# A change to a kernel

A Trainium2 kernel in Tile. Each change is traced through the code before it is run; then its result is given, and at the end why.

## The inputs

The reference program's inputs, by name, type and shape:

~~~text
x: float32 [4, 64, 64, 128]
L0_conv_in_proj_w: float32 [512, 128]
L0_conv_conv_w: float32 [256, 1, 3, 3]
L0_conv_conv_b: float32 [256]
L0_conv_x_proj_weight: float32 [4, 40, 256]
L0_conv_dt_projs_weight: float32 [4, 256, 8]
L0_conv_dt_projs_bias: float32 [4, 256]
L0_conv_A_logs: float32 [1024, 16]
L0_conv_Ds: float32 [1024]
L0_conv_out_norm_w: float32 [256]
L0_conv_out_norm_b: float32 [256]
L0_conv_out_proj_w: float32 [128, 256]
L1_conv_w1: float32 [128, 128, 16, 2]
L1_conv_w2: float32 [128, 128, 16, 2]
L1_conv_ff_w0: float32 [128, 512]
L1_conv_ff_b0: float32 [512]
L1_conv_ff_w1: float32 [512, 128]
L1_conv_ff_b1: float32 [128]
L1_conv_ln_g: float32 [128]
L1_conv_ln_b: float32 [128]
L2_conv_key_w: float32 [1, 16, 16, 9, 2]
L2_conv_key_skip_w: float32 [1, 16]
L2_conv_key_skip_b: float32 [16]
L2_conv_query_w: float32 [1, 16, 16, 9, 2]
L2_conv_query_skip_w: float32 [1, 16]
L2_conv_query_skip_b: float32 [16]
L2_conv_value_w: float32 [1, 16, 16, 9, 2]
L2_conv_value_skip_w: float32 [1, 16]
L2_conv_value_skip_b: float32 [16]
L2_conv_proj_w: float32 [16, 1, 32, 17, 2]
L2_conv_proj_skip_w: float32 [16, 1]
L2_conv_proj_skip_b: float32 [1]
L2_conv_norm1_g: float32 [1]
L2_conv_norm1_b: float32 [1]
L2_conv_attn_norm_g: float32 [1]
L2_conv_attn_norm_b: float32 [1]
L2_conv_norm2_g: float32 [1]
L2_conv_norm2_b: float32 [1]
L2_conv_mixer_w1: float32 [1, 1, 32, 17, 2]
L2_conv_mixer_skip_w1: float32 [1, 1]
L2_conv_mixer_skip_b1: float32 [1]
L2_conv_mixer_norm_g1: float32 [1]
L2_conv_mixer_norm_b1: float32 [1]
L2_conv_mixer_w2: float32 [1, 1, 32, 17, 2]
L2_conv_mixer_skip_w2: float32 [1, 1]
L2_conv_mixer_skip_b2: float32 [1]
L2_conv_mixer_norm_g2: float32 [1]
L2_conv_mixer_norm_b2: float32 [1]
L2_conv_mixer_out_g: float32 [1]
L2_conv_mixer_out_b: float32 [1]
L3_conv_qkv_w: float32 [384, 128]
L3_conv_qkv_b: float32 [384]
L3_conv_rpb: float32 [4, 13, 13]
L3_conv_proj_w: float32 [128, 128]
L3_conv_proj_b: float32 [128]
~~~

## The kernel

This version passes the check below. Parts that the changes do not touch are left out, as marked.

~~~python
import itertools
from contextlib import ExitStack
from copy import copy
import numpy as np
import concourse.bass as bass
import concourse.tile as tile
from concourse import mybir
from concourse.masks import make_identity
F32 = mybir.dt.float32
AF = mybir.ActivationFunctionType
ALU = mybir.AluOpType
AX = mybir.AxisListType
PSUM = bass.MemoryType.PSUM
P = 128
Q = 68
NB = 4
NT = 4096
DM = 128
NJ = NT // P
CH = 512
NCH = NT // CH
K4 = 4
WD = 32 * 129 * 16
NS = 16
class Shared:
# ... lines 26 to 36 left out
        self.nc.scalar.activation(r, var, AF.Sqrt, bias=self.eps5[: shape[0]])
        self.nc.vector.reciprocal(r, r)
        return r
    def group_norm(self, src, psum, small, keep=None, tag="gt"):
        nc = self.nc
        st = small.tile([P, NCH, 6], F32, name="gn_st")
        for c in range(NCH):
# ... lines 44 to 47 left out
            if keep is not None:
                nc.scalar.copy(keep[:, c * CH : (c + 1) * CH], ps)
# ... lines 50 to 67 left out
def layer0(sh, A, x_in, x_out, scr):
    tc, nc = sh.tc, sh.nc
    with ExitStack() as ctx:
        pool = lambda name, bufs, **kw: ctx.enter_context(tc.tile_pool(name=name, bufs=bufs, **kw))
        wp = pool("l0w", 1)
        tmp = pool("l0tmp", 2)
        small = pool("l0small", 2)
        ps = pool("l0ps", 1, space=PSUM)
        psx = pool("l0psx", 3, space=PSUM)
        psm = pool("l0psm", 1, space=PSUM)
        psy = pool("l0psy", 1, space=PSUM)
        nc.scalar.preload_act_table_set("natural_log_exp_and_others")
        w_in = wp.tile([P, 4, P], F32, name="w_in")
        nc.sync.dma_start(w_in, A["in_proj"].rearrange("i (m d) -> i m d", d=P))
        cols = wp.tile([P, 14], F32, name="cols")
        nc.sync.dma_start(cols, A["l0_cols"])
        conv_b = cols[:, 0:2]
        Ds = cols[:, 2:10].rearrange("p (k s) -> p k s", k=K4)
# ... lines 86 to 88 left out
        w_x = wp.tile([P, 2, K4, 48], F32, name="w_x")
        nc.sync.dma_start(w_x, A["x_proj"].rearrange("(s p) k c -> p s k c", p=P))
        w_dt = wp.tile([65, K4, 2 * P], F32, name="w_dt")
        nc.vector.memset(w_dt, 0.0)
        nc.sync.dma_start(w_dt[0:8], A["dt_proj"])
        nc.sync.dma_start(w_dt[64:65], A["dt_bias"])
        xds = [wp.tile([65, CH], F32, name=f"xd{n}") for n in range(2)]
        for xd in xds:
            nc.vector.memset(xd, 0.0)
            nc.vector.memset(xd[64:65, :], 1.0)
        def exp_rstd(pool, var, shape, tag):
            r = pool.tile(shape, F32, name=tag)
            nc.scalar.activation(r, var, AF.Ln, bias=sh.eps5[: shape[0]])
            nc.scalar.activation(r, r, AF.Exp, scale=-0.5)
# ... lines 103 to 121 left out
        for s in range(2):
            tap = taps[:, s]
            nc.vector.tensor_tensor(tap, tap, w_in[:, s : s + 1, :].to_broadcast([P, 9, P]), ALU.mult)
        tiles = lambda ap: ap.rearrange("(q p) d -> p q d", p=P)
        def before(b, bank, later):
            st = small.tile([P, NCH, 6], F32, name="gn_st")
            for c in range(NCH):
                yield "l"
                t = tmp.tile([P, 4, DM], F32, name="xs", tag="t2", bufs=4)
                nc.sync.dma_start(t, tiles(x_in(b)[c * CH : (c + 1) * CH, :]))
                yield "m"
                pt = bank("gn_ps")
                for q in range(4):
                    nc.tensor.transpose(pt[:, q * P : (q + 1) * P], t[:, q, :], sh.ident)
                later("dve", lambda c=c, pt=pt: nc.vector.bn_stats(st[:, c, :], pt))
            yield "m"
            s_, o_ = sh.group_scale(st, psm, small, "m", exp_rstd)
            for c in range(NCH):
                yield "l"
                r0, r1 = max(8 * c - 1, 0), min(8 * c + 9, 64)
                j0, j1 = r0 // 2, (r1 + 1) // 2
                t = tmp.tile([P, 6, DM], F32, name="xt", bufs=1)
                nc.sync.dma_start(t[:, 0 : j1 - j0], tiles(x_in(b)[j0 * P : j1 * P, :]))
                xn = tmp.tile([P, 10, 66], F32, name="xn")
                nc.gpsimd.memset(xn[:, :, 0:66:65], 0.0)
                if c == 0:
                    nc.gpsimd.memset(xn[:, 0, :], 0.0)
# ... lines 149 to 155 stand in the diff
                        nc.tensor.transpose(pt[:, (q - j) * P : (q - j + 1) * P], t[:, q - j0, :], sh.ident)
                    a, z = max(r0, 2 * j), min(r1, 2 * e)
                    later(
                        "dve",
# ... lines 160 to 162 left out
                        s_,
# ... lines 164 to 167 left out
                for s in range(2):
                    yield "z"
                    zp = bank("zp")
                    nc.tensor.matmul(zp, lhsT=w_in[:, 2 + s, :], rhs=xn[:, 1:9, 1:65], start=True, stop=True)
                    silu(zp, 0.0, 0.0, scr(f"z{b % 3}")[s, :, c * CH : (c + 1) * CH], later, (0, 0, 1))
                for s in range(2):
                    for t in range(9):
                        yield "c"
                        if t == 0:
                            pm = bank("cv")
# ... lines 178 to 185 left out
                    bias = conv_b[:, s : s + 1], conv_nb[:, s : s + 1]
                    xo = silu(pm, *bias, scr(f"xr{b % 2}")[s, :, c * CH : (c + 1) * CH], later, (0, 1, 2))
                    later("act0", by_columns, xo, scr(f"xw{b % 2}")[s], c, slots=4)
        def silu(v, bias, minus, dst, later, wait):
            e = tmp.tile([P, CH], F32, name="e", tag="t2", bufs=4)
            def product():
                nc.vector.scalar_tensor_tensor(e, v, bias, e, ALU.add, ALU.mult)
                nc.sync.dma_start(dst, e)
            later("act0", nc.scalar.activation, e, v, AF.Exp, scale=-1.0, bias=minus)
            later("act1", nc.scalar.activation, e, e, AF.Ln, bias=1.0, slots=1 + wait[0])
            later("act0" if wait[1] else "act2", nc.scalar.activation, e, e, AF.Exp, scale=-1.0, slots=1 + wait[1])
            later("dve", product, slots=1 + wait[2])
# ... lines 198 to 204 stand in the diff
                yield "l"
                rows = slice(c * CH, (c + 1) * CH)
                y = tmp.tile([P, 4, 2 * P], F32, name="yf", tag="t4", bufs=4)
                nc.sync.dma_start(y, tiles(scr(f"y2{b % 2}")[rows, :]))
                z = tmp.tile([P, 2, CH], F32, name="zf", tag="t4", bufs=4)
                nc.sync.dma_start(z, scr(f"z{b % 3}")[:, :, rows].rearrange("s p t -> p s t"))
# ... lines 211 to 214 left out
                later("act1", nc.scalar.activation, rs, mv[:, :, 1], AF.Ln, bias=sh.eps5)
                yield "n"
                nb = spare("nb")[:, 0:4]
                nc.scalar.activation(nb, rs, AF.Exp, scale=-0.5)
                for q in range(4):
                    later("dve", normed, y[:, q, :], mv[:, q, 0:1], nb[:, q : q + 1])
                yg = tmp.tile([P, 2, CH], F32, name="yg", bufs=2)
                for s in range(2):
                    yield "m"
                    pt = spare("pg")
                    for q in range(4):
                        nc.tensor.transpose(pt[:, q * P : (q + 1) * P], y[:, q, s * P : (s + 1) * P], sh.ident)
                    norm = dict(scale=on_w[:, s : s + 1], bias=on_b[:, s : s + 1])
                    later("act0", nc.scalar.activation, yg[:, s, :], pt, AF.Identity, **norm)
                yield "f"
                xr = tmp.tile([P, 4, DM], F32, name="xr", tag="t2", bufs=4)
                nc.sync.dma_start(xr, tiles(x_in(b)[rows, :]))
                nc.gpsimd.tensor_tensor(yg, yg, z, ALU.mult)
                yield "m"
                op = spare("op").rearrange("p (q d) -> p q d", q=4)
                for q in range(4):
                    for s in range(2):
# ... lines 237 to 243 stand in the diff
            nc.vector.tensor_tensor(xr, xr, op, ALU.add)
            nc.sync.dma_start(tiles(x_out(b)[rows, :]), xr)
        def fetch(b, k, c):
            u = tmp.tile([P, 2, CH], F32, name="u")
            pc = NCH - 1 - c if k >= 2 else c
            nc.sync.dma_start(
                u, scr(f"xw{b % 2}" if k % 2 else f"xr{b % 2}")[:, :, pc * CH : (pc + 1) * CH].rearrange("s p t -> p s t")
# ... lines 251 to 286 stand in the diff
            return Bb
        spare = lambda name: psm.tile([P, CH], F32, name=name, tag="m")
        ring = [0]
        def any_bank(name):
            ring[0] += 1
            return spare(name) if ring[0] % 4 == 0 else psx.tile([P, CH], F32, name=name, tag="x")
        for _ in before(0, any_bank, lambda place, f, *a, slots=1, **kw: f(*a, **kw)):
            pass
# ... lines 295 to 307 stand in the diff
        def transposed():
            nonlocal copied
            todo, copied = copied, None
# ... lines 311 to 324 left out
            if todo is not None:
                products(*todo)
            if pt is not None:
                hT = tmp.tile([P, 4, 2 * P], F32, name="hT")
                copied = G, q, hT
                return lambda: nc.scalar.copy(hT, pt.rearrange("p j s d -> p j (s d)"))
            return lambda: None
        def products(G, q, hT):
            U = G["unit"]
            rev = U["rev"]
            qo = 3 - q if rev else q
            e = qo // 2
            if U["yT"][e] is None:
                U["yT"][e] = psy.tile([P, 2, 2 * P], F32, name=f"yT{e}")
                if U["k"] == 0:
                    for r in range(2):
                        for s in range(2):
                            t0 = (2 * e + r) * P
                            nc.tensor.matmul(
                                U["yT"][e][:, r, s * P : (s + 1) * P],
# ... lines 345 to 351 left out
            for j in range(4):
                jo = 3 - j if rev else j
                nc.tensor.matmul(
                    U["yT"][e][32 * jo : 32 * jo + 32, qo % 2, :],
# ... lines 356 to 362 left out
            if G["g"] == 3 and q % 2:
                y, k = U["y"], U["k"]
                ye = y[:, 2 * e : 2 * e + 2, :]
                if k == 1:
                    nc.scalar.copy(ye, U["yT"][e])
                else:
                    nc.vector.tensor_tensor(ye, ye, U["yT"][e], ALU.add)
                if k == 2:
                    for r in range(2):
                        nc.vector.bn_stats(U["st"][:, 4 * U["pc"] + 2 * e + r, 0, :], y[:, 2 * e + r, :])
                if q == 3:
                    nc.sync.dma_start(U["dst"](k), y)
# ... lines 375 to 381 stand in the diff
            todo.setdefault((slot + slots, place), []).append(lambda: f(*a, **kw))
        def flush(place, at=None):
            for f in todo.pop((slot if at is None else at, place), ()):
                f()
        def flush_all():
            for at in range(slot, slot + 6):
                for place in ("dve", "act0", "act1", "act2"):
                    flush(place, at)
        with tc.manual_schedule(engines=order):
            for i, (b, k, c) in enumerate(units):
                if i % per == 0:
                    ln_st = small.tile([P, NJ, 1, 6], F32, name="ln_st")
                    if b + 1 < NB:
                        sides.insert(0, Side(before(b + 1, spare, later), 17 + 8 * 23, NS * i, 28 * NS))
                rev = k >= 2
                pc = NCH - 1 - c if rev else c
                dst = lambda n, pc=pc, b=b: tiles(scr(f"y2{b % 2}" if n == 2 else f"y{n}")[pc * CH : (pc + 1) * CH, :])
                delta, du = ready
                if c == 0:
                    state = small.tile([P, 2, NS], F32, name="state")
# ... lines 402 to 408 stand in the diff
                    if q == 0:
                        B_now = Bb
                        if g < 3:
                            Bb = broadcast(bd, g + 1)
                        elif i + 1 < len(units):
                            Bb = broadcast(bd_next, 0)
                        h = tmp.tile([P, 2, CH, 4], F32, name="h", bufs=3)
                        G = dict(unit=unit, g=g, h=h, q=0)
# ... lines 417 to 438 stand in the diff
                        nc.sync.dma_start(W, Wd[g, 0 : P * CH].rearrange("(p t a) -> p t a", p=P, a=16))
                    if q == 3:
                        queue.append(G)
                        if c < NCH - 1:
                            nc.sync.dma_start(state[:, :, 4 * g : 4 * g + 4], h[:, :, CH - 1, :])
# ... lines 444 to 455 stand in the diff
                            src = scr("y3").rearrange("(w q r) d -> r w q d", w=64, r=2)
                            for r in range(2):
                                nc.sync.dma_start(y[64 * r : 64 * r + 64], src[r, :, 4 * c : 4 * c + 4, :])
# ... lines 459 to 468 stand in the diff
                        if d.need in ("f", "l") and d.due(slot):
                            if d.need == "l":
                                d.free_at = slot + 3
# ... lines 472 to 478 stand in the diff
                        for d in sides:
                            d.finish(flush_all)
                    if b + 1 < NB:
                        sides = [Side(after(b, ln_st, later, range(NCH)), 8 * 6, NS * (i + 1) + 8, (28 if b + 2 < NB else 22) * NS)]
                elif b == NB - 1 and i % per == 3 * per // 4:
                    done = [NS * (i + 1 + n) + 8 for n in range(NCH)]
                    sides.append(Side(after(b, ln_st, later, range(NCH - 1, -1, -1)), 8 * 6, done[0], 1, done))
            while queue or copied:
                transposed()()
            for d in sides:
                d.finish(flush_all)
class Side:
    def __init__(self, pieces, count, first, slots, loads=()):
        self.pieces, self.count, self.first, self.slots, self.loads = pieces, count, first, slots, list(loads)
        self.done, self.run, self.free_at = 0, 0, first
        self.need = next(pieces)
    @property
    def inside(self):
        return self.need == "c" and self.run % 9 > 0
    def due(self, slot):
        wait = self.need == "l" and self.loads and slot < self.loads[0]
        return not wait and slot >= self.free_at and self.done * self.slots <= (slot - self.first) * self.count
    def step(self):
        if self.need == "l" and self.loads:
            self.loads.pop(0)
        self.done += 1
        self.run = self.run + 1 if self.need == "c" else 0
        self.need = next(self.pieces, None)
# ... lines 507 to 511 left out
def layer1_weights(sh, A, wp):
# ... lines 513 to 525 left out
    w["rows"] = wp.tile([P, 3, P], F32, name="rows1")
    nc.scalar.dma_start(w["rows"], A["l1_rows"].partition_broadcast(P))
# ... lines 528 to 530 left out
def layer1_image(sh, w, pools, x_dram, x_out, x=None):
    nc = sh.nc
    big, tmp, small, ps = pools
    if x is None:
        x = big.tile([P, NJ, DM], F32, name="x1")
        load_image(nc, x, x_dram)
    s_, o_ = sh.group_norm(lambda j: x[:, j, :], ps, small, tag="a")
    o8 = small.tile([P, 1], F32, name="o8")
    nc.vector.tensor_scalar(o8, o_, 8.0, None, ALU.mult)
    hT = big.tile([P, NT], F32, name="hT", bufs=1)
    for axis in range(2):
        if axis == 0:
            xa = x
        else:
            xa = big.tile([P, NJ, DM], F32, name="xa", bufs=1)
# ... lines 546 to 572 stand in the diff
            for q in range(4):
                l0 = 4 * (4 * g + q)
                nc.tensor.transpose(pt[:, q, :], G[:, l0 : l0 + 4].rearrange("p l m c -> p (l m c)"), sh.ident)
            GT = tmp.tile([P, 4, P], F32, name="GT1")
            nc.scalar.copy(GT, pt)
            for q in range(0, 4, 2):
# ... lines 579 to 587 left out
                l0 = 4 * (4 * g + q)
                hv = hT.rearrange("p (h w) -> p h w", w=64)
                if axis == 0:
                    nc.vector.tensor_copy(hv[:, l0 : l0 + 8, :], ph)
                else:
                    hv = hv.rearrange("p h w -> p w h")[:, l0 : l0 + 8, :]
                    nc.vector.tensor_tensor(hv, hv, ph, ALU.add)
    for c in range(NCH):
# ... lines 596 to 621 left out
        xc = x[:, 4 * c : 4 * c + 4, :]
# ... lines 623 to 629 left out
def layer1(sh, A, x_in, x_out, l2w, wt):
    tc, nc = sh.tc, sh.nc
    with ExitStack() as ctx:
# ... lines 633 to 638 left out
        for b in range(NB):
            layer1_image(sh, w, pools, x_in(b), x_out(b), x if b == 0 else None)
            if b == 0:
                setup = pool("l2set", 1)
                later = layer2_weights(sh, A, l2w, setup, pools[3], wt)
        return later
def layer2_weights(sh, A, wp, setup, ps, wt):
# ... lines 646 to 660 left out
    rows = load("rows16", [P, 6, 16], A["l2_rows"].partition_broadcast(P), setup)
# ... lines 662 to 686 left out
    W = setup.tile([Q, 32, 16], F32, name="Wpv")
# ... lines 688 to 713 left out
    tt = nc.vector.tensor_tensor
# ... lines 715 to 739 left out
        self.nc, self.free, self.t, self.first = nc, {}, 0.0, None
# ... lines 741 to 752 left out
        self.free[name] = end
# ... lines 754 to 788 left out
def layer2_image(sh, w, pools, x_in, x_out, scr, wt, parity, beside):
    nc = sh.nc
    big, tmp, small, ps = pools
    T = [P, NJ, DM]
    C4 = [slice(8 * c, 8 * c + 8) for c in range(4)]
    scal = lambda n: w["scal"][:, n : n + 1]
    tt, ts = nc.vector.tensor_tensor, nc.vector.tensor_scalar
# ... lines 796 to 798 left out
    large = lambda name, shape=T: big.tile(shape, F32, name=name, tag="big", bufs=7)
    held = lambda shape, name: ps.tile(shape, F32, name=name, tag=f"held{parity}", bufs=1)
    def token_stats(src):
# ... lines 802 to 813 left out
        tt(d, st[:, :, 1:6:3], pm[:, 0, :].unsqueeze(2).to_broadcast([P, NJ, 2]), ALU.subtract)
# ... lines 815 to 820 left out
    def norm_scale(var, n, name):
        sc = col(name)
        nc.scalar.activation(sc, var, AF.Sqrt, bias=sh.eps5)
# ... lines 824 to 831 left out
    def affine(out, src, sc, sf, c):
        for j in range(8 * c, 8 * c + 8):
            if sf is None:
                nc.scalar.activation(out[:, j, :], src[:, j, :], AF.Copy, scale=sc[:, j : j + 1])
            else:
                nc.scalar.activation(
                    out[:, j, :], src[:, j, :], AF.Identity, scale=sc[:, j : j + 1], bias=sf[:, j : j + 1]
                )
# ... lines 840 to 854 stand in the diff
        def columns(g0):
            S = tmp.tile([P, 4, 2, P], F32, name="S2", bufs=3)
            for e in range(0, 4, 2):
# ... lines 858 to 867 left out
                nc.scalar.copy(S[:, e : e + 2].rearrange("p g q c -> p (g q c)"), pa.rearrange("p g m -> p (g m)"))
# ... lines 869 to 871 left out
        for g0 in range(0, 16, 4):
            S_next = columns(g0 + 4) if g0 < 12 else None
            for u in range(2):
                pb = ps.tile([P, 4, DM], F32, name="pb", tag="b")
                for q in range(2):
                    nc.tensor.matmul(
                        pb,
                        lhsT=w["bd"][64 * u : 64 * u + 64, q, :],
# ... lines 880 to 892 left out
    for c in range(NCH):
        pg = ps.tile([P, CH], F32, name="pg", tag="a")
# ... lines 895 to 898 left out
    s_, o_ = sh.group_scale(gst, ps, small, "a")
# ... lines 900 to 907 left out
    for n, c in enumerate(C4):
        xc = xg[:, c, :]
        tt(xc, xc, so[:, 0:1, :].to_broadcast([P, 8, DM]), ALU.mult)
        tt(xc, xc, so[:, 1:2, :].to_broadcast([P, 8, DM]), ALU.add)
        rows = slice(1024 * n, 1024 * n + 1024)
# ... lines 913 to 920 left out
    for n, v in enumerate((sc, sf)):
        for a in range(2):
            tt(
                M2[:, n, a],
                v.unsqueeze(2).to_broadcast([P, NJ, 2]),
                pick.unsqueeze(1).to_broadcast([P, NJ, 2]),
# ... lines 927 to 945 left out
    U = yield from dft_y(xg)
    Xs = own([P, 32, Q], "Xs", tmp)
    for g in range(8):
        px = ps.tile([64, 4, Q], F32, name="px", tag="b")
# ... lines 950 to 956 stand in the diff
            dc = Xs[0:64, 0, 0:Q:51]
            tt(dc, dc, sfT[:64].to_broadcast([64, 2]), ALU.add)
        if g % 4 == 3:
            nc.sync.dma_start(Xs[64:128, 4 * g - 12 : 4 * g + 4, :], Xs[0:64, 4 * g - 12 : 4 * g + 4, :])
# ... lines 961 to 970 left out
    pG = held([64, 64], "pG")
    n_done = 0
    V_last = None
# ... lines 974 to 987 stand in the diff
        yield False
    pT = ps.tile([P, 5, 64], F32, name="pT", tag="a")
    for n in range(5):
# ... lines 991 to 996 left out
    Z = large("Z2", [P, 4, 16, 64])
    H = [P, 16, 64]
    for n, (t1, t2) in enumerate(((0, 1), (1, 0), (2, 3))):
        Zn, zt = Z[:, n], Z[:, 3]
        nc.gpsimd.tensor_tensor(
            zt, TT[:, t2 : t2 + 1, :].to_broadcast(H), w["W2"][:, n, :].unsqueeze(2).to_broadcast(H), ALU.mult
        )
        tt(Zn, TT[:, t1 : t1 + 1, :].to_broadcast(H), w["W1"][:, n, :].unsqueeze(2).to_broadcast(H), ALU.mult)
        if n == 2:
            tt(Zn, Zn, w["Wb"].unsqueeze(2).to_broadcast(H), ALU.add)
# ... lines 1007 to 1085 left out
    else:
        for g in range(4):
# ... lines 1088 to 1105 left out
            for pz, (_, _, Zn) in zip(pzs, beside):
                nc.scalar.copy(Zn[:, :, 8 * g : 8 * g + 8], pz.rearrange("p r t -> p t r"))
# ... lines 1108 to 1125 left out
    ts(B1, B1, scal(5), scal(6), ALU.add, ALU.mult)
    ts(B1, B1, scal(7), scal(9), ALU.add, ALU.add)
    yield False
    def spectral(src, mix):
# ... lines 1130 to 1146 stand in the diff
        return sp
    m = large("m")
    for c in range(4):
        by_rows(m, z, A2, c, ALU.mult)
# ... lines 1151 to 1193 left out
    for n, c in enumerate(C4):
        rows = slice(1024 * n, 1024 * n + 1024)
# ... lines 1196 to 1202 left out
def layer2(sh, w, wp, x_in, x_out, scr, wt):
    tc, nc = sh.tc, sh.nc
    with ExitStack() as ctx:
        pool = lambda name, bufs, **kw: ctx.enter_context(tc.tile_pool(name=name, bufs=bufs, **kw))
        ps = pool("l2ps", 3, space=PSUM)
# ... lines 1208 to 1213 left out
        tmp, small, big = pool("l2tmp", 1), pool("l2small", 1), pool("l2big", 1)
# ... lines 1215 to 1218 left out
        free = [0, 1]
# ... lines 1220 to 1226 left out
def layer3(sh, A, x_in, out, v_pads):
    tc, nc = sh.tc, sh.nc
    tt = nc.vector.tensor_tensor
    with ExitStack() as ctx:
# ... lines 1231 to 1243 left out
        scale = 32**-0.5
# ... lines 1245 to 1256 left out
        big, tmp, small = pool("l3big", 2), pool("l3tmp", 2), pool("l3small", 4)
# ... lines 1258 to 1261 left out
        def front(b):
            ring = itertools.count()
            def bank(name):
# ... lines 1265 to 1273 left out
            for c in range(NCH):
                pg = bank("pg3")
# ... lines 1276 to 1280 left out
            s_, o_ = sh.group_scale(st, psM, small, "m")
            yield
            for c in range(0, NT, NT // 2):
                xc = xn[:, c : c + NT // 2]
                nc.vector.tensor_scalar(xc, xc, s_, o_, ALU.mult, ALU.add)
            yield
            for c in range(NCH):
                pv = bank("pv3").rearrange("p (q d) -> p q d", q=4)
# ... lines 1289 to 1298 left out
                rows = v_pads[b % 2][3 + 8 * c : 11 + 8 * c, 3:67, :].rearrange("(q r) c d -> r c q d", r=2)
# ... lines 1300 to 1302 left out
            for c in range(NCH):
# ... lines 1304 to 1307 left out
                nc.scalar.activation(
# ... lines 1309 to 1311 left out
                    bias=w["qkv_b"][:, 1:2],
                )
                yield
        def queries(b, by):
            pq = psM.tile([P, CH], F32, name="pq3", tag="m")
            nc.tensor.matmul(
                pq, lhsT=w["qkv"][:, 0:P], rhs=image[b][1][:, by * CH : (by + 1) * CH], start=True, stop=True
            )
            q = tmp.tile([P, 8, 64], F32, name="q3")
            nc.scalar.activation(
# ... lines 1322 to 1324 left out
                bias=qb,
                scale=scale,
            )
            V = tmp.tile([98, 8, 2, P], F32, name="V3", bufs=3)
            for bx in range(8):
                for half in range(2):
                    r0 = 8 * by + 7 * half
# ... lines 1332 to 1340 left out
        def project(b, by, OT):
            pj = psM.tile([P, 4, DM], F32, name="pj3", tag="m")
            for q in range(4):
                nc.tensor.matmul(
                    pj[:, q, :],
                    lhsT=OT[:, 2 * q : 2 * q + 2, :].rearrange("p r c -> p (r c)"),
                    rhs=w["proj"],
                    start=True,
                    stop=True,
                )
            ot = tmp.tile([P, 4, DM], F32, name="ot3")
            tt(ot, pj, w["proj_b"].unsqueeze(1).to_broadcast([P, 4, DM]), ALU.add)
            tt(ot, ot, image[b][0][:, 4 * by : 4 * by + 4, :], ALU.add)
            nc.sync.dma_start(out(b)[by * CH : (by + 1) * CH, :].rearrange("(q p) d -> p q d", p=P), ot)
        engines = {mybir.EngineType.PE, mybir.EngineType.Activation, mybir.EngineType.DVE, mybir.EngineType.Pool}
        units = {}
        later = []
        pieces = iter(())
        with tc.manual_schedule(engines=engines):
            for _ in front(0):
                pass
            rows = {0: queries(0, 0)}
            for s in range(NU + 6):
# ... lines 1364 to 1379 left out
                if s < NU:
                    q, V = rows[s // 4]
# ... lines 1382 to 1408 left out
                later = []
                if s - 5 in units:
# ... lines 1411 to 1426 left out
                    if o2 == 3:
                        OT = tmp.tile([P, 8, 64], F32, name="OT")
# ... lines 1429 to 1444 left out
def network(tc, A, out):
    nc = tc.nc
    with ExitStack() as ctx:
        const = ctx.enter_context(tc.tile_pool(name="const", bufs=1))
        dram = ctx.enter_context(tc.tile_pool(name="dram", bufs=1, space=bass.MemoryType.DRAM))
        sh = Shared(tc, const, A)
        x1, x2, x3 = ([dram.tile([NT, DM], F32, name=f"x{n}_{b}") for b in range(NB)] for n in (1, 2, 3))
        scr = [dram.tile([NT, DM], F32, name=f"scr{n}") for n in range(4)]
        wt = dram.tile([32, 2, 8 * Q], F32, name="wt2")
        l0 = {n: dram.tile([NT, 2 * P], F32, name=f"l0_{n}") for n in ("y0", "y1", "y20", "y21", "y3")}
        l0 |= {n: dram.tile([2, P, NT], F32, name=f"l0_{n}") for n in ("xr0", "xr1", "xw0", "xw1", "z0", "z1", "z2")}
        l0 |= {f"W{n}": dram.tile([4, WD], F32, name=f"l0_W{n}") for n in ("00", "01", "10", "11")}
        l0 |= {f"B{n}": dram.tile([NS, CH], F32, name=f"l0_B{n}") for n in range(3)}
        layer0(sh, A, lambda b: A["x"][b], lambda b: x1[b], l0.__getitem__)
        l2w = ctx.enter_context(tc.tile_pool(name="l2w", bufs=1))
# ... lines 1460 to 1463 left out
def constants():
# ... lines 1465 to 1475 left out
    quad = np.zeros((2, 128, 4, 17))
# ... lines 1477 to 1484 left out
    gram = np.stack([full] * 4)
# ... lines 1486 to 1496 left out
    bd = np.stack([np.kron(np.eye(2), np.cos(th).T), np.kron(np.eye(2), np.sin(th).T)])
# ... lines 1498 to 1520 left out
def lay_out(i):
# ... lines 1522 to 1563 left out
    def quad(blocks):
# ... lines 1565 to 1613 left out
def kernel(**inputs):
# ... lines 1615 to 1618 left out
    for name, a in {**constants(), **lay_out({k: np.asarray(v) for k, v in inputs.items()})}.items():
        arrays[f"in_{name}"] = a
        A[name] = nc.dram_tensor(f"in_{name}", a.shape, mybir.dt.from_np(a.dtype), kind="ExternalInput").ap()
# ... lines 1622 to 1626 left out
~~~

## The check

Each version is built for the chip and then run in the instruction-level simulator with its race detector on. The run must end, and the outputs must be finite and agree with the reference within bounds. A version can fail by a data race, a semaphore race, a deadlock, NaN or inf, wrong values, a read of memory that it has not written, or a refusal by the build. The simulator fills memory that was never written with NaN and refuses most reads of bytes that still belong to an earlier tile. Tile gives a tile its slot at its first write; tiles of one tag take their slots in the order in which the code first writes them, while other ready work may be reordered; a deadlock over slots is found when the kernel is built.

## Change 1, to the kernel above

~~~diff
--- before.py
+++ after.py
@@ -149,7 +149,7 @@
                 if c == NCH - 1:
                     nc.gpsimd.memset(xn[:, 9, :], 0.0)
                 for j in range(j0, j1, 3):
-                    yield "m"
+                    yield "x"
                     e = min(j + 3, j1)
                     pt = bank("x_ps")
                     for q in range(j, e):
@@ -198,7 +198,7 @@
             return e
         def by_columns(xo, dst, c):
             xw = tmp.tile([P, 64, 8], F32, name="xw", tag="t2", bufs=4)
-            nc.scalar.copy(xw, xo.rearrange("p (h w) -> p w h", w=64))
+            nc.scalar.copy(xw.rearrange("p w h -> p h w"), xo.rearrange("p (h w) -> p h w", w=64))
             nc.sync.dma_start(dst.rearrange("p (w h) -> p w h", h=64)[:, :, 8 * c : 8 * c + 8], xw)
         def after(b, st, later, bands):
             for c in bands:
@@ -237,7 +237,7 @@
                         nc.tensor.matmul(
                             op[:, q, :], lhsT=yg[:, s, q * P : (q + 1) * P], rhs=w_out[:, s, :], start=(s == 0), stop=(s == 1)
                         )
-                later("dve", residual, b, rows, xr, op)
+                later("dve", residual, b, rows, xr, op, slots=2)
         def normed(y, mean, factor):
             nc.vector.scalar_tensor_tensor(y, y, mean, factor.to_broadcast([P, 2 * P]), ALU.subtract, ALU.mult)
         def residual(b, rows, xr, op):
@@ -251,36 +251,40 @@
             )
             return u, (u[:, :, ::-1] if k >= 2 else u)
         def inputs(k, c, u, par):
-            xd_ps = spare("xd_ps")[0:48, :]
+            xd, bd, Wd = xds[c % 2], scr(f"B{(NCH * k + c) % 3}"), scr(f"W{k // 2}{par}")
+            delta = tmp.tile([P, 2, CH], F32, name="delta")
+            du = tmp.tile([P, 2, CH], F32, name="du")
+            bank = {}
+            def project():
+                bank["x"] = spare("xd_ps")[0:48, :]
+                for s in range(2):
+                    nc.tensor.matmul(bank["x"], lhsT=w_x[:, s, k, :], rhs=u[:, s, :], start=(s == 0), stop=(s == 1))
+            def rows():
+                nc.scalar.copy(xd[0:24, :], bank["x"][0:24, :])
+                nc.sync.dma_start(bd, xd[8:24, :])
+            def blocks():
+                Ct = tmp.tile([48, 32, 16], F32, name="Ct")[32:48]
+                nc.scalar.copy(Ct, bank["x"][32:48, :].rearrange("n (a t) -> n t a", t=32))
+                for g in range(4):
+                    flat = Wd[g, 496 : 496 + 32 * 127 * 16] if k >= 2 else Wd[g]
+                    cells = flat.rearrange("(t m a) -> t m a", t=32, a=16)[:, 0:97:32, :].rearrange("t n a -> n t a")
+                    nc.sync.dma_start(cells, Ct[4 * g : 4 * g + 4])
+            def step(s):
+                bank[s] = spare("dp")
+                nc.tensor.matmul(bank[s], lhsT=w_dt[:, k, s * P : (s + 1) * P], rhs=xd, start=True, stop=True)
+            def grown(s):
+                nc.scalar.activation(delta[:, s, :], bank[s], AF.Exp)
+            def logged(s):
+                nc.scalar.activation(delta[:, s, :], delta[:, s, :], AF.Ln, bias=1.0)
+            def limited(s):
+                nc.vector.scalar_tensor_tensor(delta[:, s, :], delta[:, s, :], 88.0, bank[s], ALU.min, ALU.max)
+            def weigh():
+                nc.gpsimd.tensor_tensor(du, delta, u, ALU.mult)
+            do = dict(x=project, xc=rows, cc=blocks, du=weigh)
             for s in range(2):
-                nc.tensor.matmul(xd_ps, lhsT=w_x[:, s, k, :], rhs=u[:, s, :], start=(s == 0), stop=(s == 1))
-            yield
-            xd = xds[c % 2]
-            nc.scalar.copy(xd[0:24, :], xd_ps[0:24, :])
-            yield
-            Ct = tmp.tile([48, 32, 16], F32, name="Ct")[32:48]
-            nc.scalar.copy(Ct, xd_ps[32:48, :].rearrange("n (a t) -> n t a", t=32))
-            bd = scr(f"B{(NCH * k + c) % 3}")
-            nc.sync.dma_start(bd, xd[8:24, :])
-            Wd = scr(f"W{k // 2}{par}")
-            for g in range(4):
-                flat = Wd[g, 496 : 496 + 32 * 127 * 16] if k >= 2 else Wd[g]
-                cells = flat.rearrange("(t m a) -> t m a", t=32, a=16)[:, 0:97:32, :].rearrange("t n a -> n t a")
-                nc.sync.dma_start(cells, Ct[4 * g : 4 * g + 4])
-            yield bd, Wd
-            delta = tmp.tile([P, 2, CH], F32, name="delta")
-            for s in range(2):
-                dp = spare("dp")
-                nc.tensor.matmul(dp, lhsT=w_dt[:, k, s * P : (s + 1) * P], rhs=xd, start=True, stop=True)
-                yield
-                nc.scalar.activation(delta[:, s, :], dp, AF.Exp)
-                nc.scalar.activation(delta[:, s, :], delta[:, s, :], AF.Ln, bias=1.0)
-                yield
-                nc.vector.scalar_tensor_tensor(delta[:, s, :], delta[:, s, :], 88.0, dp, ALU.min, ALU.max)
-                yield
-            du = tmp.tile([P, 2, CH], F32, name="du")
-            nc.gpsimd.tensor_tensor(du, delta, u, ALU.mult)
-            yield delta, du
+                for name, f in dict(d=step, e=grown, l=logged, m=limited).items():
+                    do[f"{name}{s}"] = lambda s=s, f=f: f(s)
+            return do, (delta, du), bd, Wd
         def broadcast(bd, g):
             Bb = tmp.tile([P, 4, CH], F32, name="Bb", bufs=3)
             nc.sync.dma_start(Bb, bd[4 * g : 4 * g + 4, :].partition_broadcast(P))
@@ -295,13 +299,12 @@
         units = [(b, k, c) for b in range(NB) for k in (1, 3, 0, 2) for c in range(NCH)]
         per = len(units) // NB
         u, v = fetch(*units[0])
-        coming = inputs(*units[0][1:], v, 0)
-        next(coming)
-        next(coming)
-        bd, Wd = next(coming)
+        do, ready, bd, Wd = inputs(*units[0][1:], v, 0)
+        for name in ("x", "xc"):
+            do[name]()
         Bb = broadcast(bd, 0)
-        for ready in coming:
-            pass
+        for name in ("cc", "d0", "e0", "l0", "m0", "d1", "e1", "l1", "m1", "du"):
+            do[name]()
         LAG = 7
         queue = []
         copied = None
@@ -375,7 +378,29 @@
         order = {mybir.EngineType.PE, mybir.EngineType.Activation, mybir.EngineType.DVE, mybir.EngineType.Pool}
         sides = []
         taken = 0
-        BUSY = range(6, 11)
+        TABLE = {
+            (6, "pe"): ("x",),
+            (7, "act1"): ("xc", "cc"),
+            (7, "pe"): ("d0",),
+            (8, "act0"): ("e0",),
+            (8, "act2"): ("l0",),
+            (9, "dve"): ("m0",),
+            (9, "pe"): ("d1",),
+            (10, "act0"): ("e1",),
+            (10, "act2"): ("l1",),
+            (11, "dve"): ("m1",),
+            (12, "pool"): ("du",),
+        }
+        SIDE = dict(
+            m={0, 1, 2, 4, 5, 11, 12, 13, 14, 15},
+            x={0, 1, 4, 5, 11, 12, 13, 14, 15},
+            n={0, 1, 2, 3, 4, 11, 12, 14, 15},
+            z={0, 1, 2, 3, 4, 11, 12, 13, 14, 15},
+            c={11},
+            f=(),
+            l=(),
+        )
+        SPACE = dict(m=1, x=1, n=1, z=2, c=3)
         todo = {}
         slot = 0
         def later(place, f, *a, slots=1, **kw):
@@ -402,7 +427,11 @@
                     nc.gpsimd.memset(state, 0.0)
                 unit = dict(k=k, rev=rev, pc=pc, u=u, yT=[None, None], started=set(), st=ln_st, dst=dst)
                 Ws = unit["Ws"] = {}
-                coming = None
+                do = None
+                def steps(n, place):
+                    if do is not None:
+                        for name in TABLE.get((n, place), ()):
+                            do[name]()
                 for n in range(NS):
                     slot = NS * i + n
                     g, q = divmod(n, 4)
@@ -417,22 +446,18 @@
                     dB = tmp.tile([P, 2, CH], F32, name="dB", bufs=3)
                     nc.gpsimd.tensor_tensor(dB, du, B_now[:, q : q + 1, :].to_broadcast([P, 2, CH]), ALU.mult)
                     flush("dve")
-                    if i + 1 < len(units) and n in (9, 11):
-                        next(coming)
+                    steps(n, "dve")
                     for s in range(2):
                         dA = psx.tile([P, CH], F32, name="dA", tag="x")
                         nc.scalar.activation(dA, delta[:, s, :], AF.Exp, scale=A_neg[:, k, s, n : n + 1])
                         nc.vector.tensor_tensor_scan(
                             h[:, s, :, q], dA, dB[:, s, :], state[:, s, n : n + 1], ALU.mult, ALU.add
                         )
-                        if s == 0 and i + 1 < len(units):
-                            if n in (7, 8, 10):
-                                next(coming)
-                        elif n == 7 and i + 1 < len(units):
-                            bd_next, Wd_next = next(coming)
+                        steps(n, f"act{s}")
                         flush(f"act{s}")
                     copy = transposed() if slot >= LAG else (lambda: None)
                     copy()
+                    steps(n, "act2")
                     flush("act2")
                     if q == 2:
                         W = Ws[g] = tmp.tile([P, 32, 16], F32, name="W", bufs=4)
@@ -444,12 +469,9 @@
                     if i + 1 < len(units):
                         if n == 1:
                             u_next, v_next = fetch(*units[i + 1])
-                        if n == 6:
-                            coming = inputs(*units[i + 1][1:], v_next, (i + 1) % 2)
-                        if n in (6, 7, 9):
-                            next(coming)
-                        if n == 13:
-                            ready = next(coming)
+                            do, ready_next, bd_next, Wd_next = inputs(*units[i + 1][1:], v_next, (i + 1) % 2)
+                    steps(n, "pe")
+                    steps(n, "pool")
                     if n == 10:
                         y = unit["y"] = tmp.tile([P, 4, 2 * P], F32, name="y", tag="t4", bufs=4)
                         if k == 0:
@@ -459,10 +481,9 @@
                         elif k != 1:
                             nc.sync.dma_start(y, dst(1 if k == 3 else 0))
                     inside = [d for d in sides if d.inside]
-                    free = n not in BUSY and not inside and slot >= taken
-                    able = dict(f=False, l=False, m=free, n=free and n != 5, z=free and n != 5, c=free and n == 11)
-                    for d in inside or [d for d in sides if able[d.need] and d.due(slot)][:1]:
-                        taken = slot + dict(m=1, n=2, z=2, c=3)[d.need]
+                    free = not inside and slot >= taken
+                    for d in inside or [d for d in sides if free and n in SIDE[d.need] and d.due(slot)][:1]:
+                        taken = slot + SPACE[d.need]
                         d.free_at = slot + 1
                         d.step()
                     for d in sides:
@@ -472,7 +493,7 @@
                             d.step()
                     sides = [d for d in sides if d.need]
                 if i + 1 < len(units):
-                    u, bd, Wd = u_next, bd_next, Wd_next
+                    u, bd, Wd, ready = u_next, bd_next, Wd_next, ready_next
                 if i % per == per - 1:
                     slot += 1
                     if b + 1 < NB:
@@ -546,27 +567,26 @@
             xv = x_dram.rearrange("(h w2 w1) d -> w1 h w2 d", w1=2, w2=32)
             for q in range(2):
                 nc.sync.dma_start(xa[64 * q : 64 * q + 64], xv[q])
-        U = tmp.tile([P, 64, 3, 16], F32, name="U1", bufs=1)
+        U = tmp.tile([P, 3, 16, 64], F32, name="U1", bufs=1)
         for g in range(NJ // 4):
             pu = ps.tile([P, 4 * 96], F32, name="pu", tag="a")
             for q in range(4):
                 nc.tensor.matmul(pu[:, q * 96 : q * 96 + 96], lhsT=xa[:, 4 * g + q, :], rhs=w["an"], start=True, stop=True)
             nc.scalar.activation(
-                U[:, 8 * g : 8 * g + 8].rearrange("p l c m -> p (l c m)"), pu, AF.Identity, scale=s_
+                U.rearrange("p c m l -> p (c m) l")[:, :, 8 * g : 8 * g + 8],
+                pu.rearrange("p (l k) -> p k l", l=8),
+                AF.Identity,
+                scale=s_,
             )
-        nc.vector.tensor_scalar(U[:, :, 1, 0], U[:, :, 1, 0], o8, None, ALU.add)
+        nc.vector.tensor_scalar(U[:, 1, 0, :], U[:, 1, 0, :], o8, None, ALU.add)
         G = tmp.tile([P, 64, 16, 2], F32, name="G1", bufs=1)
         wm = w["w1"] if axis == 0 else w["w2"]
         for g in range(4):
             pg = ps.tile([P, 4, 2, 64], F32, name="pg", tag="b")
             for q in range(4):
                 m = 4 * g + q
-                nc.tensor.matmul(
-                    pg[:, q], lhsT=wm[:, m, 0, :], rhs=U[:, :, 1:3, m].rearrange("p l c -> p c l"), start=True, stop=False
-                )
-                nc.tensor.matmul(
-                    pg[:, q], lhsT=wm[:, m, 1, :], rhs=U[:, :, 0:2, m].rearrange("p l c -> p c l"), start=False, stop=True
-                )
+                nc.tensor.matmul(pg[:, q], lhsT=wm[:, m, 0, :], rhs=U[:, 1:3, m, :], start=True, stop=False)
+                nc.tensor.matmul(pg[:, q], lhsT=wm[:, m, 1, :], rhs=U[:, 0:2, m, :], start=False, stop=True)
             nc.vector.tensor_copy(G.rearrange("p l m c -> p m c l")[:, 4 * g : 4 * g + 4], pg)
         for g in range(4):
             pt = ps.tile([P, 4, P], F32, name="pt", tag="a")
@@ -840,15 +860,12 @@
     def by_rows(out, src, v, c, op):
         tt(out[:, C4[c], :], src[:, C4[c], :], v[:, C4[c]].unsqueeze(2).to_broadcast([P, 8, DM]), op)
     def dft_y(src):
-        U = large("U2", [P, 2, 32, 64])
+        U = large("U2", [P, 64, 2, 32])
         for g in range(NJ // 4):
             pu = ps.tile([P, 4, P], F32, name="pu", tag="a")
             for q in range(4):
                 nc.tensor.matmul(pu[:, q, :], lhsT=src[:, 4 * g + q, :], rhs=w["an"], start=True, stop=True)
-            nc.scalar.copy(
-                U.rearrange("p q r t -> p (q r) t")[:, :, 8 * g : 8 * g + 8],
-                pu.rearrange("p j m -> p (j m)").rearrange("p (t k) -> p k t", t=8),
-            )
+            nc.scalar.copy(U[:, 8 * g : 8 * g + 8].rearrange("p t q r -> p (t q r)"), pu.rearrange("p q m -> p (q m)"))
             yield g == 7
         return U
     def synthesis(Z, put):
@@ -950,7 +967,7 @@
         for e in range(4):
             for q in range(2):
                 nc.tensor.matmul(
-                    px[:, e, :], lhsT=U[:, q, 4 * g + e, :], rhs=w["quad"][:, q, :], start=(q == 0), stop=(q == 1)
+                    px[:, e, :], lhsT=U[:, :, q, 4 * g + e], rhs=w["quad"][:, q, :], start=(q == 0), stop=(q == 1)
                 )
         nc.scalar.activation(Xs[0:64, 4 * g : 4 * g + 4, :], px, AF.Copy, scale=scT[:64])
         if g == 0:
@@ -974,14 +991,14 @@
     for v, r0, r1 in ((1, 0, 8), (2, 8, 9), (0, 9, 16), (3, 16, 17), (0, 17, 24), (1, 24, 32), (None, 0, 0)):
         nr = r1 - r0
         if nr:
-            V = tmp.tile([66, 8, 64], F32, name="V2", tag="S2", bufs=3)
-            pv = ps.tile([66, nr, 64], F32, name="pv", tag="a")
+            V = tmp.tile([66, 64, 8], F32, name="V2", tag="S2", bufs=3)
+            pv = ps.tile([66, 64, nr], F32, name="pv", tag="a")
             for q in range(2):
-                nc.tensor.matmul(pv, lhsT=w["gram"][:, v, q, :], rhs=U[:, q, r0:r1, :], start=(q == 0), stop=(q == 1))
-            nc.scalar.copy(V[:, :nr, :], pv)
+                nc.tensor.matmul(pv, lhsT=w["gram"][:, v, q, :], rhs=U[:, :, q, r0:r1], start=(q == 0), stop=(q == 1))
+            nc.scalar.copy(V[:, :, :nr], pv)
         if V_last is not None:
             for e in range(V_last[1]):
-                Ve = V_last[0][:, e, :]
+                Ve = V_last[0][:, :, e]
                 nc.tensor.matmul(pG, lhsT=Ve, rhs=Ve, start=(n_done == 0), stop=(n_done == 31))
                 n_done += 1
         V_last = V, nr
@@ -1130,17 +1147,12 @@
         U = yield from dft_y(src)
         Zm = own([Q, 64, 32], "Zp", tmp)
         for g in range(4):
-            px = ps.tile([Q, 32, 16], F32, name="pq", tag="b")
+            px = ps.tile([Q, 16, 32], F32, name="pq", tag="b")
             for q in range(2):
                 nc.tensor.matmul(
-                    px, lhsT=w["quad"][:, q, :], rhs=U[:, q, :, 16 * g : 16 * g + 16], start=(q == 0), stop=(q == 1)
+                    px, lhsT=w["quad"][:, q, :], rhs=U[:, 16 * g : 16 * g + 16, q, :], start=(q == 0), stop=(q == 1)
                 )
-            tt(
-                Zm[:, 16 * g : 16 * g + 16, :],
-                px.rearrange("p r t -> p t r"),
-                mix.unsqueeze(1).to_broadcast([Q, 16, 32]),
-                ALU.mult,
-            )
+            tt(Zm[:, 16 * g : 16 * g + 16, :], px, mix.unsqueeze(1).to_broadcast([Q, 16, 32]), ALU.mult)
             yield g == 3
         sp = large("sp")
         yield from synthesis(Zm, lambda u, g0, p: nc.scalar.copy(at(sp, u, g0), p))
~~~

### Trace

1. Hunks in order.
 - `yield "x"` renames the need of the `x_ps` piece.
 - `by_columns` writes `xw` through a transposed output view.
 - `residual` gets `slots=2`. It reads the one-buffer PSUM tag `m` of `psm`.
 - `inputs` becomes a dict of closures over `xd`, `Ct`, `delta`, `du`, scratch `B*`/`W*` and tag `m`. The preamble calls them by name.
 - `TABLE`, `SIDE`, `SPACE` and `steps` replace `BUSY`, `able` and `next(coming)`. `ready_next` is swapped at the unit end.
 - Layer 1: `U1` goes from [P,64,3,16] to [P,3,16,64].
 - Layer 2: `U2` goes from [P,2,32,64] to [P,64,2,32], `V2` to [66,64,8], `pv` to [66,64,nr], `pq` to [Q,16,32].

2. `by_columns`: `xw` is [P,64,8] in (w,h). Its view "p h w" is [P,8,64], and `xo.rearrange("p (h w) -> p h w", w=64)` is [P,8,64] too. Element (h,w) lands at w*8+h, as before. The DMA still reads (w,h). Closed.

3. The table, for unit i+1 while unit i runs. At n=1 `inputs(...)` only names `delta` and `du`; their slots come at first write, n=8 and n=12. Pool `l0tmp` has 2 buffers, and unit i's `delta` holds one. Unit i-1's `delta` was last read in its slot 15. Fits.
 - n=6 pe: `x` writes the bank.
 - n=7 act1: `xc` and `cc` read it. n=7 pe: `d0` takes the bank and reads `xd`, which `xc` wrote.
 - n=8: `e0` in act0 writes `delta[:,0]`, `l0` in act2 follows.
 - n=9 dve: `m0` reads bank 0. n=9 pe: `d1` takes the bank.
 - n=10: `e1`, `l1`. n=11 dve: `m1`. n=12 pool: `du`.
 Each bank's last reader is traced before the next bank's first writer. Closed.

4. Names. Is `bd_next` set before use? `broadcast(bd_next, 0)` runs at n=12; it is set at n=1, and `rows` stores to it at n=7. In the preamble `x`, `xc` precede `broadcast`, then `cc` and the rest. `steps` reads `do` late: None at n=0, the new dict from n=1, None throughout the last unit. The lambdas bind `s=s, f=f`. `ready_next` is assigned at n=1 and swapped after slot 15, so `delta, du = ready` picks the finished pair. Closed.

5. Side pieces against bank `m`.
 - m at n=5: the statistics or `pg` reader runs in slot 6 dve or act0, before `project` at 6 pe.
 - z at n=4: `silu` with (0,0,1) has its product at slot 6 dve, before `project`; n=5 is excluded for z.
 - n at 4: `normed` runs at slot 5 dve.
 - c: nine taps from n=11 end at n=3; the product comes 3 slots later, at 6 dve, before `project`. The first tap at 11 pe follows `m1` at 11 dve.
 - `SPACE["n"]` falls to 1: `nb` is read at t+1 dve and the next piece takes the bank at the end of t+1.
 - x: part of its `later` call is left out, so its slot count is not visible.

6. `residual` with `slots=2` while `SPACE["m"]` stays 1. Take `op` written at the end of slot t. Another piece may take tag `m` at the end of t+1, while `residual` reads `op` only in slot t+2. Is this a cycle? The new tile waits for the release of `op`, which depends on all its accessors. With `op` at n=5, `project` on PE at 6 waits for `residual` in `flush("dve")` of slot 7. Before that flush DVE needs the scans of slot 6, whose `dA` ACT writes earlier in slot 6, and the PE work of `transposed()` in slot 6, issued before `project`. Nothing needs `project` until act1 of slot 7. PE stalls and then proceeds.

7. Same question for pieces that use more than PE. `n` writes `nb` from ACT at the end of t+1, so ACT would wait for DVE in t+2. No entry stands ahead of `residual` in that DVE list. No cycle. For z, x and `pg` the readers come in t+2 or later; those on DVE are appended after `residual`.

8. The dangerous case is `group_scale(st, psm, ...)` in `before`, which issues a whole chain at once. If it put a DVE read of its bank at the end of t+1, that read would stand before `residual` in DVE order and wait for it: a deadlock. Can it follow an `op`? `before` starts at slot 0 of the image, and its group step has done=16, due at 16*448/201 = 35.7. By hand the eight m steps fall at 4, 11, 15, 20, 27, 31, 36, 43, with l steps at 0, 5, 12, 16, 21, 28, 32, 37. The group step follows at 44 (n=12), and `before` stands first in `sides`. `after` starts at 8, and its `op` is done=5, due at 8+5*448/48 = 54.7. For the image with 22*NS it is 8+36.7 = 44.7, but that is `after(b)` with b+2 = NB, which runs in the last image, where no `before` exists.

9. Step 8 is checked at that edge. `28 if b + 2 < NB else 22` gives 28 for b=0 and 1, 22 for b=2. During image 3 no `before` is inserted, because `b + 1 < NB` is false. So no group step follows an `op`, and the cycle closes on the schedule.

10. Is a late `residual` lost? The last `after` has load times `NS*(i+1+n)+8`. For n=7 that lies past the last unit, so its side is still present and `d.finish(flush_all)` runs, covering six slots. In earlier images pending entries are flushed in following slots or by `flush_all`. `xr` holds one of four `t2` slots one slot longer; short-lived `e` tiles free theirs.

11. Layer 1: `pu` is 8 l by 48 (c m). Output `(c m) l` sliced to 8 columns is [P,48,8], matching `p k l`. `U[:, 1, 0, :]` is the old `U[:, :, 1, 0]`. The rhs `U[:, 1:3, m, :]` is [P,2,64], as is `pg[:, q]`. All 64 columns are written by the 8 groups. Closed.

12. Layer 2: `pu` order is t, then (q r), so a straight copy fills [P,8,2,32]. `U[:, :, q, 4*g+e]` is [P,64] over t. `pv` at nr=8 is 64*8*4 = 2048 bytes, one bank. `V[:, :, :nr]` is written and only e<nr read. `px` [Q,16,32] also fills 2 KiB and matches `Zm` and `mix.unsqueeze(1)`. TensorE reads strided SBUF through its access pattern along the partition, and sizes are unchanged. Further uses of `U` in left-out lines cannot be seen.

13. Weighing. No certain fault is found. The riskiest new access is `op` read at t+2 after another tile of tag `m` has been requested. It closes through `flush("dve")` at the start of slot t+2 and through the group step at 44, before the first `op` at 55 or later. What remains is how manual scheduling treats that early request. The forecast is a pass, with a build-time deadlock as the main alternative.

Verdict before the run: it passes the check (chance of passing: 80 in 100).

### Result

The version passed the check. It also gave the right result on a Trainium2 chip.

## Why change 1 passed

A near version deadlocked:

~~~text
DeadlockException: Deadlock detected!
Tile xt_3291 (needed by I-3292, InstDMACopy from kernel.py::144) is waiting for a slot of tag 'xt' (without tag= or offset=, a tile's tag is its name) of pool 'l0tmp' (bufs=1); all of that tag's slots are held by xt_2028.
Tile gn_ps_1058 (needed by I-1059, InstMatmult from kernel.py::135) is waiting for a slot of tag 'm' of pool 'l0psm' (bufs=1); all of that tag's slots are held by dp_1030.
Tile Bb_1282 (needed by I-1283, InstDMACopy from kernel.py::290) is waiting for a slot of tag 'Bb' (without tag= or offset=, a tile's tag is its name) of pool 'l0tmp' (bufs=3); all of that tag's slots are held by Bb_1063, Bb_1172, Bb_951.
[cut]
~~~

From that version to this one (the hunks that bear on the fault; 9 others are left out):

~~~diff
--- before.py
+++ after.py
@@ -379,6 +379,27 @@
         sides = []
         taken = 0
-        BUSY = range(6,11)
-        TABLE = {(5, 'pe'): ('x',), (6, 'act0'): ('xc',), (7, 'act0'): ('cc',), (7, 'pe'): ('d0',), (8, 'act0'): ('e0',), (9, 'act0'): ('l0',), (10, 'dve'): ('m0',), (10, 'pe'): ('d1',), (11, 'act0'): ('e1',), (12, 'act0'): ('l1',), (13, 'dve'): ('m1',), (13, 'pool'): ('du',)}
+        TABLE = {
+            (6, "pe"): ("x",),
+            (7, "act1"): ("xc", "cc"),
+            (7, "pe"): ("d0",),
+            (8, "act0"): ("e0",),
+            (8, "act2"): ("l0",),
+            (9, "dve"): ("m0",),
+            (9, "pe"): ("d1",),
+            (10, "act0"): ("e1",),
+            (10, "act2"): ("l1",),
+            (11, "dve"): ("m1",),
+            (12, "pool"): ("du",),
+        }
+        SIDE = dict(
+            m={0, 1, 2, 4, 5, 11, 12, 13, 14, 15},
+            x={0, 1, 4, 5, 11, 12, 13, 14, 15},
+            n={0, 1, 2, 3, 4, 11, 12, 14, 15},
+            z={0, 1, 2, 3, 4, 11, 12, 13, 14, 15},
+            c={11},
+            f=(),
+            l=(),
+        )
+        SPACE = dict(m=1, x=1, n=1, z=2, c=3)
         todo = {}
         slot = 0
@@ -461,8 +482,7 @@
                             nc.sync.dma_start(y, dst(1 if k == 3 else 0))
                     inside = [d for d in sides if d.inside]
-                    free = n not in BUSY and not inside and slot >= taken
-                    able = dict(f=False, l=False, m=free, n=free and n != 5, z=free and n != 5, c=free and n == 11)
-                    for d in inside or [d for d in sides if able[d.need] and d.due(slot)][:1]:
-                        taken = slot + dict(m=1, n=2, z=2, c=3)[d.need]
+                    free = not inside and slot >= taken
+                    for d in inside or [d for d in sides if free and n in SIDE[d.need] and d.due(slot)][:1]:
+                        taken = slot + SPACE[d.need]
                         d.free_at = slot + 1
                         d.step()
~~~

The tightest place is PSUM tag `m`. Pool `l0psm` has one buffer, and `xd_ps`, both `dp` banks and every side piece that takes a bank share it. The passing table places `d1` at `(9, "pe")` and its last reader `m1` at `(11, "dve")`. Side pieces, which `SIDE` allows from n=11, are issued at the end of a slot, so `m1` is already ahead of them in DVE order.

The near version put `d1` at `(10, 'pe')` and `m1` at `(13, 'dve')`, while `BUSY = range(6,11)` let a side piece run from n=11. Counting `before` by hand, its second `gn_ps` piece falls at n=11. Its `bn_stats` goes through `later("dve", ...)` and is flushed at slot 12, ahead of `m1` at 13. DVE then waits for `gn_ps`, whose transposes wait for the bank of `dp`, which is released only after `m1`.

The message names that edge: `gn_ps_1058` waits for tag `m`, held by `dp_1030`. By the order of the code `dp_1030` is the `d1` bank, since `d1` is the last tile of tag `m` written before that piece. That the `xt` and `Bb` waits follow from this one is likely. The rule comes from the code's fixed engine order plus the message's one-buffer tag: a bank's last reader must precede, on its engine, any reader of the next tile of that tag.

The trace in hindsight. The forecast was right. Steps 3 and 5 decide it: in the table each bank's last reader is placed before the next bank's writer, and "The first tap at 11 pe follows `m1` at 11 dve". The near version broke that order, with a `gn_ps` piece in place of the tap, though step 13 ranks the `op` bank as riskier. The recounts hold: group step at 44, first `op` beside a `before` due at 55, `pv` 2048 bytes. Step 8 rests partly on the left-out body of `group_scale`; step 5 leaves the slot count of `x` open, and step 12 other uses of `U`. The passing build settles the doubt that the early request of tag `m` before `residual` would deadlock.

To carry over. When a hand-made issue table moves work that shares a one-buffer PSUM tag with optional side pieces, check for every slot where a side piece may start that the previous tile's last reader is issued ahead of the side piece's own readers on that engine.
